# A change to a kernel

A Trainium2 kernel in raw Bass for eight cores. Each change is traced through the code before it is run; then its result is given, and at the end why.

## The inputs

From the reference program:

~~~python
kernel_name = 'mk_seq_preln_d1_jaxref_2048_1afed4'
def setup_inputs(seed: int = 0):
    np.random.seed(seed)
    _w = jnp.asarray
    def _L0_attn_setup():
        import jax, jax.numpy as jnp
        import numpy as np
        HEADS = 16
        key = jax.random.key(seed)
        ks = jax.random.split(key, 5)
        B, T, D = (2, 2048, 2048)
        s = 0.02
        return {'x': jax.random.normal(ks[0], (B, T, D), dtype=jnp.float32), 'Wq': jax.random.normal(ks[1], (D, D), dtype=jnp.float32) * s, 'Wk': jax.random.normal(ks[2], (D, D), dtype=jnp.float32) * s, 'Wv': jax.random.normal(ks[3], (D, D), dtype=jnp.float32) * s, 'Wo': jax.random.normal(ks[4], (D, D), dtype=jnp.float32) * s}
    _L0_attn_in = _L0_attn_setup()
    def _L0_ffn_setup():
        import jax, jax.numpy as jnp
        import numpy as np
        NORM_EPS = 1e-05
        def _quant_input(x):
            s = 127.0 / jnp.clip(jnp.max(jnp.abs(x), axis=-1, keepdims=True), 1e-05, None)
            return jnp.clip(jnp.round(x * s), -128.0, 127.0) / s
        def _rmsnorm(x, w, eps):
            return x * jax.lax.rsqrt(jnp.mean(x * x, axis=-1, keepdims=True) + eps) * w
        key = jax.random.key(seed)
        k0, k1, k2 = jax.random.split(key, 3)
        dim, hidden = (2048, 5632)
        x = jax.random.normal(k0, (4, 2048, dim), dtype=jnp.float32)
        w13 = jax.random.normal(k1, (2 * hidden, dim), dtype=jnp.float32) * 0.02
        w2 = jax.random.normal(k2, (dim, hidden), dtype=jnp.float32) * 0.02
        norm_w = jnp.ones((hidden,), dtype=jnp.float32)
        return {'x': x, 'w13': w13, 'w2': w2, 'norm_w': norm_w}
    _L0_ffn_in = _L0_ffn_setup()
    _d = {
        "L0_attn_x": _L0_attn_in["x"],
        "L0_attn_Wq": _L0_attn_in["Wq"],
        "L0_attn_Wk": _L0_attn_in["Wk"],
        "L0_attn_Wv": _L0_attn_in["Wv"],
        "L0_attn_Wo": _L0_attn_in["Wo"],
        "L0_ffn_w13": _L0_ffn_in["w13"],
        "L0_ffn_w2": _L0_ffn_in["w2"],
        "L0_ffn_norm_w": _L0_ffn_in["norm_w"],
    }
    _x0 = _d["L0_attn_x"]
    _d["L0_attn_x"] = jax.random.normal(jax.random.fold_in(jax.random.key(seed), 1), (4, 2048, 2048), dtype=_x0.dtype)
    del _x0
    return _d
~~~

## The kernel

This version passes the check below.

~~~python
import contextlib
import numpy as np
import concourse.bass as bass
import concourse.mybir as mybir
from concourse.alu_op_type import AluOpType
from concourse.bass_utils import run_bass_kernel_spmd
F32 = mybir.dt.float32
BF16 = mybir.dt.bfloat16
AF = mybir.ActivationFunctionType
AX = mybir.AxisListType
ADD = AluOpType.add
SUB = AluOpType.subtract
MUL = AluOpType.mult
MAXOP = AluOpType.max
EPS = 1e-5
MAGIC = 12582912.0
RSCALE = 1.0 / 32.0
T, D, H, F = 2048, 2048, 16, 5632
TQ = T // 2
NB = T // 128
NQB = TQ // 128
DC = D // 128
FB = F // 128
NP = FB // 11
ISC = 1.0 / float(np.sqrt(T))
KIB = 1024
BASE = 16512
STEPS = []
for _i in range(NQB):
    if _i < 4:
        STEPS.append((_i, _i * 128, 512))
    STEPS.append((_i, max(512, _i * 128), TQ))
NS = len(STEPS)
FIRST = [k for k in range(NS) if STEPS[k][1] == STEPS[k][0] * 128]
PRE = []
for _b in range(NB):
    PRE.append([("V", 0, _b)])
    for _s, _at in enumerate((5, 8, 12, 15)):
        if _b == _at:
            PRE[_b].append(("K", 0, _s))
            if _s < 2:
                PRE[_b].append(("Q", 0, _s))
MAIN = []
for _h in range(H):
    m = []
    if _h < H - 1:
        m += [("K", _h + 1, 0), ("K", _h + 1, 2), ("Q", _h + 1, 0),
              ("Q", _h + 1, 1), ("K", _h + 1, 1), ("K", _h + 1, 3)]
        if _h % 4 == 0:
            m.insert(1, ("S", _h // 4, 0))
        g = _h // 4
        if g < 3 and _h % 4 < 3:
            lo, hi = ((0, 6), (6, 11), (11, 16))[_h % 4]
            m += [("V", g + 1, b) for b in range(lo, hi)]
    else:
        m += [("O", 0, 0), ("O", 1, 0)]
    MAIN.append(m)
UNITS = {"V": 16, "K": 16, "Q": 16, "S": 14, "O": 15}
TILES = [x for seg in PRE for x in seg] + [x for m in MAIN for x in m]
INDEX = {x: n for n, x in enumerate(TILES)}
def last_index(kind, a):
    return max(n for x, n in INDEX.items() if x[0] == kind and x[1] == a)
def proj_bank(n):
    return n if n < 4 else n % 2
def fill_counts(h):
    total = sum(UNITS[x[0]] for x in MAIN[h])
    return [(k + 1) * total // NS - k * total // NS for k in range(NS)]
def tiles_done(h, k):
    upto = sum(fill_counts(h)[:k + 1])
    before = upto - fill_counts(h)[k]
    out, at = [], 0
    for x in MAIN[h]:
        at += UNITS[x[0]]
        if before < at <= upto:
            out.append(x)
    return out
FT = [(0, 0), (1, 0), (0, 1), (1, 1)]
for _f in range(2, FB - 4):
    FT += [(_f, 0), (_f, 1)]
FT += [(_f, 0) for _f in range(FB - 4, FB)] + [(_f, 1) for _f in range(FB - 4, FB)]
NT = len(FT)
LAST_OF_HALF = [max(t for t in range(NT) if FT[t][1] == hf) for hf in range(2)]
LAST_OF_FB = [max(t for t in range(NT) if FT[t][0] == fb) for fb in range(FB)]
def build_program():
    nc = bass.Bass("TRN2", target_bir_lowering=False)
    xt_d = nc.dram_tensor("xt", [T, D], F32, kind="ExternalInput").ap()
    wqk_d = nc.dram_tensor("wqk", [H, 128, 2 * D], F32, kind="ExternalInput").ap()
    wv_d = nc.dram_tensor("wv", [4, 128, DC * 512], F32, kind="ExternalInput").ap()
    wo_d = nc.dram_tensor("wo", [4, 128, DC * 512], F32, kind="ExternalInput").ap()
    w13_d = nc.dram_tensor("w13", [FB, 128, 2 * D], F32, kind="ExternalInput").ap()
    w2_d = nc.dram_tensor("w2", [4, 128, FB * 512], F32, kind="ExternalInput").ap()
    nw_d = nc.dram_tensor("nw", [128, FB], F32, kind="ExternalInput").ap()
    id_d = nc.dram_tensor("ident", [128, 128], F32, kind="ExternalInput").ap()
    mask_d = nc.dram_tensor("masks", [128, 256], F32, kind="ExternalInput").ap()
    out_d = nc.dram_tensor("out", [TQ, D], F32, kind="ExternalOutput").ap()
    x1sp_d = nc.dram_tensor("x1sp", [TQ, D], F32, kind="ExternalOutput").ap()
    def place(name, offset, cols, dtype):
        return nc.alloc_sbuf_tensor_at(name, [128, cols], dtype, offset=BASE + offset)
    identb = place("identb", 0, 128, BF16)
    identf = place("identf", 256, 128, F32)
    masks = place("masks_sb", 768, 256, F32)
    onesb = place("onesb", 1792, 128, BF16)
    onesf = place("onesf", 2048, 128, F32)
    ind = place("ind", 2560, 64, BF16)
    cnt = place("cnt", 2688, 8, F32)
    epsc = place("epsc", 2720, 1, F32)
    nw = place("nw_sb", 2752, FB, F32)
    nw2 = place("nw2", 3904, FB, F32)
    bst = [place(f"bst{i}", 2944 + 96 * i, 24, F32) for i in range(2)]
    vsuf = [place(f"vsuf{i}", 3136 + 128 * i, 32, F32) for i in range(2)]
    cols = place("cols", 3392, 128, F32)
    mv = [cols[:, 2 * i:2 * i + 2] for i in range(2)]
    sd = [cols[:, 4 + i:5 + i] for i in range(2)]
    rstd = [cols[:, 6 + i:7 + i] for i in range(2)]
    nmr = [cols[:, 8 + i:9 + i] for i in range(2)]
    mx1 = cols[:, 10:11]
    s1 = [cols[:, 12 + i:13 + i] for i in range(2)]
    rs1 = cols[:, 16:24]
    rs2 = cols[:, 24:32]
    t3 = cols[:, 32:40]
    mx4 = cols[:, 40:44]
    ss4 = cols[:, 44:48]
    ms4 = cols[:, 48:52]
    sd4 = cols[:, 52:56]
    ri4 = cols[:, 56:60]
    kap4 = cols[:, 60:64]
    mt4 = cols[:, 64:68]
    s24 = cols[:, 68:72]
    sc4 = cols[:, 72:76]
    lnx = place("lnx", 4 * KIB, DC * T, BF16)
    att = place("att", 68 * KIB, H * TQ, BF16)
    vt = [place("vt0", 100 * KIB, NB * 512, BF16), place("vt1", 132 * KIB, NB * 512, BF16)]
    wv = place("wv_sb", 116 * KIB, DC * 512, BF16)
    wqk = [place(f"wqk{i}", (148 + 8 * i) * KIB, 2 * D, BF16) for i in range(2)]
    qf = [place(f"qf{i}", (164 + 2 * i) * KIB, TQ, BF16) for i in range(2)]
    kf = [place(f"kf{i}", (168 + 4 * i) * KIB, T, BF16) for i in range(2)]
    pvu = [place(f"pvu{i}", (176 + 2 * i) * KIB, 512, F32) for i in range(2)]
    zs = [place(f"zs{i}", (180 + 2 * i) * KIB, 512, F32) for i in range(2)]
    rz = [place(f"rz{i}", (184 + 2 * i) * KIB, 512, F32) for i in range(2)]
    eb = [place(f"eb{i}", (188 + 2 * i) * KIB, 1024, BF16) for i in range(3)]
    xin = [place(f"xin{i}", (68 + 8 * i) * KIB, D, F32) for i in range(3)]
    xhat = [place(f"xhat{i}", (92 + 4 * i) * KIB, D, BF16) for i in range(2)]
    wo = [place("wo0", 100 * KIB, DC * 512, BF16), place("wo1", 116 * KIB, DC * 512, BF16),
          place("wo2", 36 * KIB, DC * 512, BF16), place("wo3", 52 * KIB, DC * 512, BF16)]
    xqfm = place("xqfm", 4 * KIB, DC * TQ, BF16)
    x1s = [place(f"x1s{i}", (148 + 8 * i) * KIB, D, F32) for i in range(3)]
    yb = place("yb", 132 * KIB, D, F32)
    xq = [place(f"xq{i}", (140 + 4 * i) * KIB, D, BF16) for i in range(2)]
    arena = place("arena", 36 * KIB, FB * TQ, BF16)
    mxacc = place("mxacc", 124 * KIB, TQ, F32)
    sqacc = place("sqacc", 128 * KIB, TQ, F32)
    slab = [place(f"slab{i}", o * KIB, 2 * D, BF16) for i, o in enumerate((194, 186, 132, 140))]
    rt = [place(f"rt{i}", (172 + 2 * i) * KIB, 512, F32) for i in range(2)]
    ut = [place(f"ut{i}", (176 + 2 * i) * KIB, 512, F32) for i in range(2)]
    sq = [place(f"sq{i}", (180 + 2 * i) * KIB, 512, F32) for i in range(2)]
    sbc = place("sbc", 202 * KIB, TQ, F32)
    dg = place("dg", 170 * KIB, 512, F32)
    zt = [place(f"zt{i}", (194 + 2 * i) * KIB, 512, F32) for i in range(3)]
    w2s = [place(f"w2s{i}", o * KIB, 11 * 512, BF16)
           for i, o in enumerate((148, 4, 124, 172, 159, 15, 135, 183))]
    ot = [place(f"ot{i}", o * KIB, 512, F32)
          for i, o in enumerate((26, 28, 30, 32, 34, 146, 200, 170))]
    es = contextlib.ExitStack()
    PS = es.enter_context(nc.psum_tensor("PS", [128, 4096], F32))
    PSb = PS[:].bitcast(BF16)
    sem = lambda name: es.enter_context(nc.semaphore(name))
    def bank(b, w=512):
        return PS[:, b * 512: b * 512 + w]
    d_const = sem("d_const")
    d_constb = sem("d_constb")
    d_x = [sem(f"d_x{i}") for i in range(3)]
    d_wv0 = [sem(f"d_wv0{i}") for i in range(4)]
    d_wv = sem("d_wv")
    d_x0 = [sem(f"d_x0{i}") for i in range(4)]
    d_wqk = [sem(f"d_wqk{i}") for i in range(2)]
    d_wo = [sem(f"d_wo{i}") for i in range(4)]
    d_xr = [sem(f"d_xr{i}") for i in range(3)]
    d_sp = [sem(f"d_sp{i}") for i in range(3)]
    d_w13 = [sem(f"d_w13{i}") for i in range(4)]
    d_w2 = [sem(f"d_w2{i}") for i in range(8)]
    d_x1r = [sem(f"d_x1r{i}") for i in range(8)]
    d_out = [sem(f"d_out{i}") for i in range(8)]
    g_acc = sem("g_acc")
    a_sd = sem("a_sd")
    a_xh = sem("a_xh")
    a_pj = sem("a_pj")
    a_exp = sem("a_exp")
    a_sd2 = sem("a_sd2")
    a_y = sem("a_y")
    a_z = sem("a_z")
    a_r = sem("a_r")
    a_sq = sem("a_sq")
    a_sd4 = sem("a_sd4")
    v_const = sem("v_const")
    v_stat = sem("v_stat")
    v_rs = sem("v_rs")
    v_ev = sem("v_ev")
    v_mask = sem("v_mask")
    v_pvu = sem("v_pvu")
    v_att = sem("v_att")
    v_wo = sem("v_wo")
    v_st2 = sem("v_st2")
    v_rs2 = sem("v_rs2")
    v_s1 = sem("v_s1")
    v_xqr = sem("v_xqr")
    v_xq = sem("v_xq")
    v_u = sem("v_u")
    v_g = sem("v_g")
    v_mx = sem("v_mx")
    v_ms = sem("v_ms")
    v_dg = sem("v_dg")
    v_bc = sem("v_bc")
    v_q = sem("v_q")
    v_o = sem("v_o")
    p_t = sem("p_t")
    p_pj = sem("p_pj")
    p_s = sem("p_s")
    p_pv = sem("p_pv")
    p_wo = sem("p_wo")
    p_t2 = sem("p_t2")
    p_f = sem("p_f")
    p_st = sem("p_st")
    p_bc = sem("p_bc")
    p_o = sem("p_o")
    p_w2 = sem("p_w2")
    NPASS = 4
    AHEAD, FIRST_RUN, LAST_RUN = 10, 4, 11
    def out_tile(idx):
        p, b = divmod(idx, 8)
        return 2 * (p // 2) + b // 4, (p % 2) * 4 + b % 4
    def pass_order(p):
        if p == 0:
            order = [(f, b) for f in range(AHEAD) for b in range(4)]
            order += [(f, b) for f in range(AHEAD) for b in (4, 5)]
            order += [(f, b) for f in range(AHEAD) for b in (6, 7)]
        else:
            order = [(f, b) for b in range(8) for f in range(FIRST_RUN)]
        order += [(f, b) for f in range(AHEAD if p == 0 else FIRST_RUN, FB - LAST_RUN)
                  for b in range(8)]
        return order + [(f, b) for b in range(8) for f in range(FB - LAST_RUN, FB)]
    blk = es.enter_context(nc.Block())
    @blk.sync
    def sync_program(sy):
        for e in range(4):
            sy.dma_start(xin[0][:, e * 512:e * 512 + 512], xt_d[0:128, e * 512:e * 512 + 512]
                         ).then_inc(d_x0[e], 16)
        for b in range(1, NB):
            if b >= 3:
                sy.wait_ge(a_xh, b - 2)
            if b == 4:
                sy.dma_start(identf[:], id_d[:]).then_inc(d_const, 16)
                sy.dma_start(masks[:], mask_d[:]).then_inc(d_const, 16)
                sy.dma_start(nw[:], nw_d[:]).then_inc(d_const, 16)
            sy.dma_start(xin[b % 3][:], xt_d[b * 128:(b + 1) * 128, :]).then_inc(d_x[b % 3], 16)
        sy.wait_ge(p_pj, max(last_index("K", H - 1), last_index("Q", H - 1)) + 1)
        for tc in range(2):
            sy.dma_start(x1s[tc][:], xt_d[tc * 128:(tc + 1) * 128, :]).then_inc(d_xr[tc], 16)
        sy.wait_ge(p_s, H * NS)
        sy.dma_start(x1s[2][:], xt_d[256:384, :]).then_inc(d_xr[2], 16)
        for tc in range(NQB):
            sy.wait_ge(v_wo, 4 * tc + 4)
            sy.dma_start(x1sp_d[tc * 128:(tc + 1) * 128, :], x1s[tc % 3][:]).then_inc(d_sp[tc % 3], 16)
            if tc + 3 < NQB:
                sy.wait_ge(a_y, tc + 1)
                sy.wait_ge(d_sp[tc % 3], 16 * (tc // 3 + 1))
                sy.dma_start(x1s[tc % 3][:], xt_d[(tc + 3) * 128:(tc + 4) * 128, :]
                             ).then_inc(d_xr[tc % 3], 16)
        for i in range(3):
            sy.wait_ge(d_sp[i], 16 * len(range(i, NQB, 3)))
        sy.wait_ge(p_f, 2 * NT)
        for p in range(NPASS):
            for i in range(8):
                e, tc = out_tile(8 * p + i)
                if p >= 1:
                    sy.wait_ge(d_out[i], 16 * p)
                elif i == 7:
                    sy.wait_ge(p_bc, 2)
                sy.dma_start(ot[i][:], x1sp_d[tc * 128:(tc + 1) * 128, e * 512:(e + 1) * 512]
                             ).then_inc(d_x1r[i], 16)
            for i in range(8):
                e, tc = out_tile(8 * p + i)
                sy.wait_ge(v_o, 8 * p + i + 1)
                sy.dma_start(out_d[tc * 128:(tc + 1) * 128, e * 512:(e + 1) * 512], ot[i][:]
                             ).then_inc(d_out[i], 16)
        for i in range(8):
            sy.wait_ge(d_out[i], 16 * NPASS)
    @blk.gpsimd
    def gpsimd_program(g):
        g.dma_start(identb[:], id_d[:]).then_inc(d_constb, 16)
        for q in range(4):
            if q == 0:
                g.wait_ge(d_x0[1], 16)
            elif q < 3:
                g.wait_ge(d_x[q], 16)
            g.dma_start(wv[:, q * 2048:(q + 1) * 2048],
                        wv_d[0][:, q * 2048:(q + 1) * 2048]).then_inc(d_wv0[q], 16)
        g.wait_ge(d_x[0], 16)
        g.dma_start(wqk[0][:], wqk_d[0]).then_inc(d_wqk[0], 16)
        g.wait_ge(p_pj, 8)
        g.dma_start(wqk[1][:], wqk_d[1]).then_inc(d_wqk[1], 16)
        g.wait_ge(p_pj, last_index("V", 0) + 1)
        g.dma_start(wv[:], wv_d[1]).then_inc(d_wv, 16)
        for h in range(2, H):
            g.wait_ge(p_pj, max(last_index("K", h - 2), last_index("Q", h - 2)) + 1)
            g.dma_start(wqk[h % 2][:], wqk_d[h]).then_inc(d_wqk[h % 2], 16)
            if h in (4, 8):
                g.wait_ge(p_pj, last_index("V", h // 4) + 1)
                g.dma_start(wv[:], wv_d[h // 4 + 1]).then_inc(d_wv, 16)
            if h == 12:
                g.wait_ge(p_pj, last_index("V", 3) + 1)
                g.dma_start(wo[1][:], wo_d[1]).then_inc(d_wo[1], 16)
            if h == 13:
                g.wait_ge(p_pv, 12 * NS)
                g.dma_start(wo[0][:], wo_d[0]).then_inc(d_wo[0], 16)
        g.wait_ge(p_pj, max(last_index("K", H - 1), last_index("Q", H - 1)) + 1)
        g.dma_start(wo[2][:], wo_d[2]).then_inc(d_wo[2], 16)
        g.dma_start(wo[3][:], wo_d[3]).then_inc(d_wo[3], 16)
        g.wait_ge(p_pv, H * NS)
        g.dma_start(slab[0][:], w13_d[0]).then_inc(d_w13[0], 16)
        g.wait_ge(v_att, 2 * H)
        g.dma_start(slab[1][:], w13_d[1]).then_inc(d_w13[1], 16)
        g.wait_ge(p_t2, 2 * NQB)
        g.dma_start(slab[2][:], w13_d[2]).then_inc(d_w13[2], 16)
        g.dma_start(slab[3][:], w13_d[3]).then_inc(d_w13[3], 16)
        def load_w2(q, el, k):
            g.dma_start(w2s[4 * el + k][:], w2_d[2 * q + el][:, k * 5632:(k + 1) * 5632]
                        ).then_inc(d_w2[4 * el + k], 16)
        for t, (fb, hf) in enumerate(FT):
            g.wait_ge(a_sq, t + 1)
            acc = sqacc[:, hf * 512:hf * 512 + 512]
            if fb == 0:
                g.tensor_copy(acc, sq[t % 2][:]).then_inc(g_acc, 1)
            else:
                g.wait_ge(g_acc, t)
                g.tensor_tensor(acc, acc, sq[t % 2][:], op=ADD).then_inc(g_acc, 1)
            for nxt in range(4, FB):
                if LAST_OF_FB[nxt - 4] == t:
                    g.wait_ge(p_f, 2 * t + 2)
                    g.dma_start(slab[nxt % 4][:], w13_d[nxt]).then_inc(d_w13[nxt % 4], 16)
            if t in (40, 44):
                el = (t - 40) // 4
                g.wait_ge(v_xq, 2 * NQB)
                for i in range(3):
                    g.wait_ge(d_sp[i], 16 * len(range(i, NQB, 3)))
                load_w2(0, el, 0)
        g.wait_ge(p_f, 2 * NT)
        load_w2(0, 0, 1)
        load_w2(0, 1, 1)
        load_w2(0, 1, 2)
        g.wait_ge(p_st, 2)
        load_w2(0, 0, 2)
        g.wait_ge(g_acc, NT)
        g.wait_ge(v_mx, NT)
        load_w2(0, 0, 3)
        load_w2(0, 1, 3)
        for k in range(4):
            for el in range(2):
                if k < 3:
                    g.wait_ge(p_w2, 2 * k + el + 1)
                else:
                    g.wait_ge(p_o, 8 + 4 * el + 4)
                load_w2(1, el, k)
    @blk.tensor
    def tensor_program(t):
        def project(n):
            kind, a, b = TILES[n]
            pb = proj_bank(n)
            if n in (4, 5):
                t.wait_ge(a_pj, n - 3)
            elif n >= 6:
                t.wait_ge(a_pj, n - 1)
            if kind == "V":
                if a > 0:
                    t.wait_ge(d_wv, 16 * a)
                else:
                    t.wait_ge(v_ev, 2 * b + 2)
                for c in range(DC):
                    if a == 0 and c % 4 == 0:
                        t.wait_ge(d_wv0[c // 4], 16)
                    ins = t.matmul(bank(pb), lnx[:, c * T + b * 128:c * T + b * 128 + 128],
                                   wv[:, c * 512:c * 512 + 512], start=(c == 0), stop=(c == DC - 1))
                    if c == DC - 1:
                        ins.then_inc(p_pj, 1)
                    yield
            elif kind in ("K", "Q"):
                t.wait_ge(d_wqk[a % 2], 16 * (a // 2 + 1))
                if a == 0:
                    t.wait_ge(v_ev, 8 * b + 8)
                w0 = D if kind == "K" else 0
                for c in range(DC):
                    ins = t.matmul(bank(pb), wqk[a % 2][:, w0 + c * 128:w0 + c * 128 + 128],
                                   lnx[:, c * T + b * 512:c * T + b * 512 + 512],
                                   start=(c == 0), stop=(c == DC - 1))
                    if c == DC - 1:
                        ins.then_inc(p_pj, 1)
                    yield
            elif kind == "S":
                t.wait_ge(a_pj, last_index("V", a) + 1)
                k = 0
                for hh in range(4):
                    for i in range(1, NQB):
                        for blkno in (i, NQB + i):
                            ins = t.matmul(PS[:, pb * 512 + hh * 8:pb * 512 + hh * 8 + 8],
                                           vt[a % 2][:, blkno * 512 + hh * 128:blkno * 512 + hh * 128 + 128],
                                           ind[:, i * 8:i * 8 + 8],
                                           start=(k == 0), stop=(k == 55), skip_group_check=True)
                            k += 1
                            if k == 56:
                                ins.then_inc(p_pj, 1)
                            if k % 4 == 0:
                                yield
            else:
                t.wait_ge(d_wo[a], 16)
                t.wait_ge(v_att, 2 * (H - 2) + 1)
                for c in range(DC - 1):
                    t.matmul(bank(pb), att[:, c * TQ:c * TQ + 128],
                             wo[a][:, c * 512:c * 512 + 512], start=(c == 0), stop=False)
                    yield
        def transposes1(b):
            t.wait_ge(a_xh, b + 1)
            if b >= 2:
                t.wait_ge(v_ev, 2 * b - 2)
            for half in range(2):
                bo = (4 + 2 * (b % 2) + half) * 1024
                for i in range(8):
                    c = half * 8 + i
                    ins = t.transpose(PSb[:, bo + i * 128:bo + i * 128 + 128],
                                      xhat[b % 2][:, c * 128:c * 128 + 128], identb[:])
                ins.then_inc(p_t, 1)
        t.wait_ge(d_constb, 16)
        t.wait_ge(v_const, 1)
        transposes1(0)
        side = [project(b) for b in range(4)]
        for q in range(4):
            for b in range(4):
                for _ in range(4):
                    next(side[b])
                if q == 0 and b < 3:
                    transposes1(b + 1)
            if q == 2:
                transposes1(4)
        n = 4
        for b in range(4, NB):
            if b + 1 < NB:
                transposes1(b + 1)
            for _ in PRE[b]:
                for _u in project(n):
                    pass
                n += 1
        def fill_stream(first):
            for m in range(first, len(TILES)):
                yield from project(m)
        stream = fill_stream(n)
        for h in range(H):
            hh, vb = h % 4, vt[(h // 4) % 2]
            for k, (i, lo, hi) in enumerate(STEPS):
                K = h * NS + k
                w = hi - lo
                half = lo // 512
                if k == 0:
                    t.wait_ge(a_pj, max(last_index("K", h), last_index("Q", h)) + 1)
                    if h % 4 == 0:
                        t.wait_ge(a_pj, last_index("V", h // 4) + 1)
                t.wait_ge(a_exp, K)
                t.matmul(bank(2, w), kf[h % 2][:, i * 128:i * 128 + 128],
                         qf[h % 2][:, lo:hi], start=True, stop=True)
                t.matmul(bank(3, w), kf[h % 2][:, TQ + i * 128:TQ + i * 128 + 128],
                         qf[h % 2][:, lo:hi], start=True, stop=True).then_inc(p_s, 1)
                for _ in range(fill_counts(h)[k]):
                    next(stream)
                t.wait_ge(a_exp, K + 1)
                if i == 0 and h >= 1:
                    t.wait_ge(v_pvu, 2 * h - 1 + half)
                o0 = lo - half * 512
                last = (i == (3 if half == 0 else 7))
                e = eb[K % 3]
                for x in range(2):
                    t.matmul(PS[:, (4 + half) * 512 + o0:(4 + half) * 512 + o0 + w],
                             vb[:, (x * NQB + i) * 512 + hh * 128:(x * NQB + i) * 512 + hh * 128 + 128],
                             e[:, x * 512:x * 512 + w], start=(i == 0 and x == 0), stop=(last and x == 1))
                for x in range(2):
                    ins = t.matmul(PS[:, (6 + half) * 512 + o0:(6 + half) * 512 + o0 + w],
                                   onesb[:], e[:, x * 512:x * 512 + w],
                                   start=(i == 0 and x == 0), stop=(last and x == 1))
                ins.then_inc(p_pv, 1)
        def transposes2(tc):
            t.wait_ge(v_xqr, tc + 1)
            if tc >= 2:
                t.wait_ge(v_xq, 2 * tc - 2)
            else:
                t.wait_ge(v_pvu, 2 * H)
            for half in range(2):
                bo = (4 + 2 * (tc % 2) + half) * 1024
                for i in range(8):
                    c = half * 8 + i
                    ins = t.transpose(PSb[:, bo + i * 128:bo + i * 128 + 128],
                                      xq[tc % 2][:, c * 128:c * 128 + 128], identb[:])
                ins.then_inc(p_t2, 1)
        for tc in range(NQB):
            for e in range(4):
                n = tc * 4 + e
                t.wait_ge(d_wo[e], 16)
                if n in (2, 3):
                    t.wait_ge(a_exp, H * NS)
                if n >= 4:
                    t.wait_ge(v_wo, n - 3)
                for c in range(DC - 1 if n < 2 else 0, DC):
                    if c == DC - 1:
                        t.wait_ge(v_att, 2 * H - 1 if tc < 4 else 2 * H)
                    elif c == 0:
                        t.wait_ge(v_att, 2 * H - 3 if tc < 4 else 2 * H - 2)
                    ins = t.matmul(bank(n % 4), att[:, c * TQ + tc * 128:c * TQ + tc * 128 + 128],
                                   wo[e][:, c * 512:c * 512 + 512], start=(c == 0), stop=(c == DC - 1))
                ins.then_inc(p_wo, 1)
            if 1 <= tc < NQB - 1:
                transposes2(tc - 1)
        def stats_transposes(hf, b0):
            t.wait_ge(v_mx, LAST_OF_HALF[hf] + 1)
            for j in range(4):
                t.transpose(PS[:, b0 * 512 + j * 128:b0 * 512 + j * 128 + 128],
                            mxacc[:, hf * 512 + j * 128:hf * 512 + j * 128 + 128], identf[:])
            t.wait_ge(g_acc, LAST_OF_HALF[hf] + 1)
            for j in range(4):
                ins = t.transpose(PS[:, (b0 + 1) * 512 + j * 128:(b0 + 1) * 512 + j * 128 + 128],
                                  sqacc[:, hf * 512 + j * 128:hf * 512 + j * 128 + 128], identf[:])
            ins.then_inc(p_st, 1)
        def broadcast(hf, b0):
            t.wait_ge(v_dg, hf + 1)
            t.matmul(bank(b0), onesf[:], dg[:], start=True, stop=True).then_inc(p_bc, 1)
        t.wait_ge(d_const, 48)
        for ti, (fb, hf) in enumerate(FT):
            b0 = 2 * (ti % 4)
            t.wait_ge(d_w13[fb % 4], 16 * (fb // 4 + 1))
            t.wait_ge(v_xq, NQB if hf == 0 else 2 * NQB)
            if ti < 2:
                t.wait_ge(v_wo, 4 * NQB - 2 + 2 * ti)
            elif ti < 4:
                t.wait_ge(v_xq, 2 * NQB)
            else:
                t.wait_ge(a_r, ti - 3)
                t.wait_ge(v_u, ti - 3)
            if ti == NT - 1:
                t.wait_ge(v_bc, 1)
            for x in range(2):
                for c in range(DC):
                    ins = t.matmul(bank(b0 + x), slab[fb % 4][:, x * D + c * 128:x * D + c * 128 + 128],
                                   xqfm[:, c * TQ + hf * 512:c * TQ + hf * 512 + 512],
                                   start=(c == 0), stop=(c == DC - 1))
                    if ti == 0 and x == 0 and c == 7:
                        transposes2(NQB - 2)
                    if ti == 1 and x == 1 and c == 7:
                        transposes2(NQB - 1)
                ins.then_inc(p_f, 1)
            if ti == NT - 4:
                stats_transposes(0, 6)
            if ti == NT - 3:
                broadcast(0, 6)
        for p in range(NPASS):
            hf = p % 2
            begun, pieces = set(), set()
            for f, b in pass_order(p):
                slot = 4 * (b // 4) + f // 11
                if slot not in pieces:
                    pieces.add(slot)
                    t.wait_ge(d_w2[slot], 16 * (p // 2 + 1))
                if b not in begun:
                    begun.add(b)
                    if p >= 1:
                        t.wait_ge(v_o, 8 * (p - 1) + b + 1)
                    elif b < 6:
                        t.wait_ge(a_r, NT - 3 + b // 2)
                        t.wait_ge(v_u, NT - 3 + b // 2)
                    else:
                        t.wait_ge(v_bc, 2)
                if p < 2 and (b in (0, 4, 6) or f < FIRST_RUN):
                    t.wait_ge(v_q, hf * FB + f + 1)
                j = b % 4
                ins = t.matmul(bank(b),
                               arena[:, f * TQ + hf * 512 + j * 128:f * TQ + hf * 512 + j * 128 + 128],
                               w2s[slot][:, (f % 11) * 512:(f % 11) * 512 + 512],
                               start=(f == 0), stop=(f == FB - 1))
                if f == FB - 1:
                    ins.then_inc(p_o, 1)
                elif p == 1 and f % 11 == 10 and j == 3:
                    ins.then_inc(p_w2, 1)
                if p == 0 and (f, b) == (5, 3):
                    stats_transposes(1, 6)
                if p == 0 and (f, b) == (5, 5):
                    broadcast(1, 6)
    @blk.scalar
    def scalar_program(s):
        def evacuate(x):
            kind, a, b = x
            n = INDEX[x]
            pb = proj_bank(n)
            s.wait_ge(p_pj, n + 1)
            if kind == "V":
                s.activation(vt[a % 2][:, b * 512:b * 512 + 512], bank(pb), AF.Copy).then_inc(a_pj, 1)
            elif kind == "K":
                s.activation(kf[a % 2][:, b * 512:b * 512 + 512], bank(pb), AF.Copy).then_inc(a_pj, 1)
            elif kind == "Q":
                s.activation(qf[a % 2][:, b * 512:b * 512 + 512], bank(pb), AF.Copy).then_inc(a_pj, 1)
            else:
                if a >= 2:
                    s.wait_ge(v_pvu, 8 * (a - 1))
                s.activation(vsuf[a % 2][:], bank(pb, 32), AF.Copy).then_inc(a_pj, 1)
        s.wait_ge(v_const, 1)
        s.activation(cols[:, 124:125], epsc[:], AF.Sqrt)
        for b in range(NB + 2):
            if b < NB:
                s.wait_ge(v_stat, b + 1)
                s.activation(sd[b % 2], mv[b % 2][:, 1:2], AF.Sqrt, bias=epsc[:]).then_inc(a_sd, 1)
                s.wait_ge(v_rs, b + 1)
                if b >= 2:
                    s.wait_ge(p_t, 2 * b - 2)
                s.activation(xhat[b % 2][:], xin[b % 3][:], AF.Identity, bias=nmr[b % 2],
                             scale=rstd[b % 2]).then_inc(a_xh, 1)
            for c in range(0, 4) if b == 5 else range(b - 2, b - 1) if b >= 6 else ():
                for x in PRE[c]:
                    evacuate(x)
        for h in range(H):
            for k, (i, lo, hi) in enumerate(STEPS):
                K = h * NS + k
                w = hi - lo
                s.wait_ge(p_s, K + 1)
                if k in FIRST:
                    s.wait_ge(v_mask, h * NQB + i + 1)
                if K >= 3:
                    s.wait_ge(p_pv, K - 2)
                src = PS[:, 1024:2048].rearrange("p (x w) -> p x w", x=2)[:, :, 0:w]
                dst = eb[K % 3][:].rearrange("p (x w) -> p x w", x=2)[:, :, 0:w]
                s.activation(dst, src, AF.Exp, scale=ISC).then_inc(a_exp, 1)
                if h < H - 1:
                    for x in tiles_done(h, k):
                        evacuate(x)
        for tc in range(NQB):
            s.wait_ge(v_st2, tc + 1)
            s.activation(sd[tc % 2], mv[tc % 2][:, 1:2], AF.Sqrt, bias=epsc[:]).then_inc(a_sd2, 1)
            s.wait_ge(v_rs2, tc + 1)
            if tc >= 1:
                s.wait_ge(v_xqr, tc)
            s.activation(yb[:], x1s[tc % 3][:], AF.Identity, bias=nmr[tc % 2],
                         scale=rstd[tc % 2]).then_inc(a_y, 1)
            s.wait_ge(v_s1, tc + 1)
            s.activation(yb[:], yb[:], AF.Copy, scale=s1[tc % 2]).then_inc(a_z, 1)
        def square(ti):
            fb, hf = FT[ti]
            s.wait_ge(v_g, ti + 1)
            if ti >= 2:
                s.wait_ge(g_acc, ti - 1)
                s.wait_ge(v_mx, ti - 1)
            s.activation(sq[ti % 2][:], arena[:, fb * TQ + hf * 512:fb * TQ + hf * 512 + 512],
                         AF.Square).then_inc(a_sq, 1)
        for ti in range(NT):
            s.wait_ge(p_f, 2 * ti + 1)
            if ti >= 2:
                s.wait_ge(v_g, ti - 1)
            s.activation(rt[ti % 2][:], bank(2 * (ti % 4)), AF.Relu, scale=RSCALE).then_inc(a_r, 1)
            if ti >= 1:
                square(ti - 1)
            if ti == NT - 4:
                s.wait_ge(v_ms, 1)
                s.activation(mt4, mx4, AF.Sqrt)
                s.activation(sd4, ms4, AF.Sqrt, bias=epsc[:]).then_inc(a_sd4, 1)
        square(NT - 1)
        s.wait_ge(v_ms, 2)
        s.activation(mt4, mx4, AF.Sqrt)
        s.activation(sd4, ms4, AF.Sqrt, bias=epsc[:]).then_inc(a_sd4, 1)
    @blk.vector
    def vector_program(v):
        lnx3 = lnx[:].rearrange("p (c w) -> p c w", w=T)
        v.memset(epsc[:], EPS)
        v.memset(onesb[:], 1.0)
        v.memset(onesf[:], 1.0)
        v.memset(ind[:], 0.0)
        v.drain()
        for i in range(1, NQB):
            v.memset(ind[:, i * 8:i * 8 + i], 1.0)
        for j in range(NQB):
            v.memset(cnt[:, j:j + 1], 128.0 * (NB - 2 - 2 * j))
        v.drain()
        v.memset(cols[:, 126:128], 0.0).then_inc(v_const, 1)
        def evac_t1(b):
            for half in range(2):
                v.wait_ge(p_t, 2 * b + half + 1)
                bo = (4 + 2 * (b % 2) + half) * 1024
                v.tensor_copy(lnx3[:, half * 8:half * 8 + 8, b * 128:b * 128 + 128],
                              PSb[:, bo:bo + 1024].rearrange("p (c w) -> p c w", w=128)).then_inc(v_ev, 1)
        def moments(x, i, landed):
            for e in range(4):
                landed(e)
                v.bn_stats(bst[i][:, 6 * e:6 * e + 6], x[:, e * 512:e * 512 + 512])
            v.drain()
            return v.bn_aggr(mv[i], bst[i][:])
        def shift_scale(i):
            v.reciprocal(rstd[i], sd[i])
            v.drain()
            return v.scalar_tensor_tensor(nmr[i], mv[i][:, 0:1], -1.0, rstd[i], op0=MUL, op1=MUL)
        for b in range(NB):
            if b >= 2:
                v.wait_ge(a_xh, b - 1)
            if b == 0:
                moments(xin[0], 0, lambda e: v.wait_ge(d_x0[e], 16)).then_inc(v_stat, 1)
            else:
                v.wait_ge(d_x[b % 3], 16 * (b // 3 + (b % 3 > 0)))
                moments(xin[b % 3], b % 2, lambda e: None).then_inc(v_stat, 1)
            if b >= 1:
                evac_t1(b - 1)
            v.wait_ge(a_sd, b + 1)
            shift_scale(b % 2).then_inc(v_rs, 1)
        evac_t1(NB - 1)
        v.wait_ge(d_const, 48)
        v.tensor_tensor(nw2[:], nw[:], nw[:], op=MUL)
        def head_sums(h, half):
            g = h // 4
            last = 6 if half == 0 else NS - 1
            v.wait_ge(p_pv, h * NS + last + 1)
            if h % 4 == 0:
                v.wait_ge(a_pj, INDEX[("S", g, 0)] + 1)
            suf = vsuf[g % 2][:, (h % 4) * 8 + half * 4:(h % 4) * 8 + half * 4 + 4]
            v.tensor_tensor(pvu[half][:].rearrange("p (j w) -> p j w", w=128),
                            bank(4 + half).rearrange("p (j w) -> p j w", w=128),
                            suf.unsqueeze(2).to_broadcast([128, 4, 128]), op=ADD)
            v.tensor_tensor(zs[half][:].rearrange("p (j w) -> p j w", w=128),
                            bank(6 + half).rearrange("p (j w) -> p j w", w=128),
                            cnt[:, half * 4:half * 4 + 4].unsqueeze(2).to_broadcast([128, 4, 128]),
                            op=ADD).then_inc(v_pvu, 1)
        def head_recip(half, piece):
            if piece == 0:
                v.drain()
            v.reciprocal(rz[half][:, piece * 256:piece * 256 + 256],
                         zs[half][:, piece * 256:piece * 256 + 256])
        def head_out(h, half):
            v.drain()
            v.tensor_tensor(att[:, h * TQ + half * 512:h * TQ + half * 512 + 512],
                            pvu[half][:], rz[half][:], op=MUL).then_inc(v_att, 1)
        mask3 = masks[:].rearrange("p (x w) -> p x w", x=2)
        for h in range(H):
            for k, (i, lo, hi) in enumerate(STEPS):
                if k not in FIRST:
                    continue
                v.wait_ge(p_s, h * NS + k + 1)
                s3 = PS[:, 1024:2048].rearrange("p (x w) -> p x w", x=2)[:, :, 0:128]
                v.tensor_tensor(s3, s3, mask3, op=MUL).then_inc(v_mask, 1)
                if i == 0 and h >= 1:
                    head_sums(h - 1, 1)
                elif i in (1, 2) and h >= 1:
                    head_recip(1, i - 1)
                elif i == 3 and h >= 1:
                    head_out(h - 1, 1)
                elif i == 4:
                    head_sums(h, 0)
                elif i in (5, 6):
                    head_recip(0, i - 5)
                elif i == 7:
                    head_out(h, 0)
        head_sums(H - 1, 1)
        head_recip(1, 0)
        head_recip(1, 1)
        head_out(H - 1, 1)
        def evac_t2(tc):
            xq3 = xqfm[:].rearrange("p (c w) -> p c w", w=TQ)
            for half in range(2):
                v.wait_ge(p_t2, 2 * tc + half + 1)
                bo = (4 + 2 * (tc % 2) + half) * 1024
                v.tensor_copy(xq3[:, half * 8:half * 8 + 8, tc * 128:tc * 128 + 128],
                              PSb[:, bo:bo + 1024].rearrange("p (c w) -> p c w", w=128)).then_inc(v_xq, 1)
        def row_scale(tc):
            v.wait_ge(a_y, tc + 1)
            v.reduce_max(mx1, yb[:], axis=AX.X, apply_absolute_value=True)
            v.drain()
            v.tensor_scalar(rs1[:, tc:tc + 1], mx1, EPS, 1.0 / 127.0, op0=MAXOP, op1=MUL)
            v.drain()
            v.reciprocal(s1[tc % 2], rs1[:, tc:tc + 1]).then_inc(v_s1, 1)
        def round_row(tc):
            v.wait_ge(a_z, tc + 1)
            if tc >= 2:
                v.wait_ge(p_t2, 2 * tc - 2)
            v.tensor_scalar(xq[tc % 2][:], yb[:], MAGIC, MAGIC, op0=ADD, op1=SUB).then_inc(v_xqr, 1)
        for tc in range(NQB):
            x1 = x1s[tc % 3]
            for e in range(4):
                n = tc * 4 + e
                v.wait_ge(p_wo, n + 1)
                v.wait_ge(d_xr[tc % 3], 16 * (tc // 3 + 1))
                v.tensor_tensor(x1[:, e * 512:e * 512 + 512], bank(n % 4),
                                x1[:, e * 512:e * 512 + 512], op=ADD).then_inc(v_wo, 1)
                if tc >= 1 and e == 0:
                    row_scale(tc - 1)
                if tc >= 1 and e == 1:
                    round_row(tc - 1)
                v.wait_ge(v_wo, n + 1)
                v.bn_stats(bst[tc % 2][:, 6 * e:6 * e + 6], x1[:, e * 512:e * 512 + 512])
            v.drain()
            v.bn_aggr(mv[tc % 2], bst[tc % 2][:]).then_inc(v_st2, 1)
            v.wait_ge(a_sd2, tc + 1)
            shift_scale(tc % 2).then_inc(v_rs2, 1)
            if tc >= 1:
                evac_t2(tc - 1)
        row_scale(NQB - 1)
        round_row(NQB - 1)
        v.drain()
        v.tensor_tensor(t3, rs1, rs1, op=MUL)
        v.drain()
        v.scalar_tensor_tensor(t3, t3, 1.0 / (RSCALE * RSCALE), rs1, op0=MUL, op1=MUL)
        def gate(ti):
            fb, hf = FT[ti]
            g0 = arena[:, fb * TQ + hf * 512:fb * TQ + hf * 512 + 512]
            v.wait_ge(a_r, ti + 1)
            v.wait_ge(p_f, 2 * ti + 2)
            v.tensor_tensor(ut[ti % 2][:], bank(2 * (ti % 4) + 1), rt[ti % 2][:], op=MUL).then_inc(v_u, 1)
            if ti >= 1 and ti - 1 != LAST_OF_HALF[0]:
                peak(ti - 1)
            v.wait_ge(v_u, ti + 1)
            v.tensor_tensor(g0, ut[ti % 2][:], rt[ti % 2][:], op=MUL).then_inc(v_g, 1)
        def peak(ti):
            fb, hf = FT[ti]
            acc = mxacc[:, hf * 512:hf * 512 + 512]
            v.wait_ge(a_sq, ti + 1)
            if fb == 0:
                v.tensor_scalar(acc, sq[ti % 2][:], nw2[:, 0:1], None, op0=MUL).then_inc(v_mx, 1)
            else:
                v.wait_ge(v_mx, ti)
                v.scalar_tensor_tensor(acc, sq[ti % 2][:], nw2[:, fb:fb + 1], acc,
                                       op0=MUL, op1=MAXOP).then_inc(v_mx, 1)
        def scales(hf, b0):
            h4 = slice(hf * 4, hf * 4 + 4)
            v.wait_ge(p_st, hf + 1)
            v.reduce_max(mx4, bank(b0).rearrange("p (j w) -> p j w", w=128), axis=AX.X)
            v.reduce_sum(ss4, bank(b0 + 1).rearrange("p (j w) -> p j w", w=128), axis=AX.X)
            v.drain()
            v.scalar_tensor_tensor(ms4, ss4, 1.0 / F, t3[:, h4], op0=MUL, op1=MUL)
            v.drain()
            v.tensor_tensor(ms4, ms4, t3[:, h4], op=MUL).then_inc(v_ms, 1)
            v.wait_ge(a_sd4, hf + 1)
            v.reciprocal(ri4, sd4)
            v.drain()
            v.tensor_tensor(kap4, t3[:, h4], ri4, op=MUL)
            v.drain()
            v.tensor_tensor(mt4, mt4, kap4, op=MUL)
            v.drain()
            v.tensor_scalar(rs2[:, h4], mt4, EPS, 1.0 / 127.0, op0=MAXOP, op1=MUL)
            v.drain()
            v.reciprocal(s24, rs2[:, h4])
            v.drain()
            v.tensor_tensor(sc4, kap4, s24, op=MUL)
            v.drain()
            if hf == 1:
                v.wait_ge(p_bc, 1)
            for j in range(4):
                ins = v.tensor_scalar(dg[:, j * 128:j * 128 + 128], identf[:], sc4[:, j:j + 1], None, op0=MUL)
            ins.then_inc(v_dg, 1)
        def spread(hf, b0):
            v.wait_ge(p_bc, hf + 1)
            v.tensor_copy(sbc[:, hf * 512:hf * 512 + 512], bank(b0)).then_inc(v_bc, 1)
        nq = [0]
        def quantize(hf, f0, f1):
            for f in range(f0, f1 + 1):
                g0 = lambda x: arena[:, x * TQ + hf * 512:x * TQ + hf * 512 + 512]
                if f < f1:
                    v.scalar_tensor_tensor(zt[(hf * FB + f) % 3][:], g0(f), nw[:, f:f + 1],
                                           sbc[:, hf * 512:hf * 512 + 512], op0=MUL, op1=MUL)
                if f > f0:
                    v.drain()
                    v.tensor_scalar(g0(f - 1), zt[(hf * FB + f - 1) % 3][:], MAGIC, MAGIC,
                                    op0=ADD, op1=SUB).then_inc(v_q, 1)
                    nq[0] += 1
        def result(idx):
            tc = out_tile(idx)[1]
            v.wait_ge(p_o, idx + 1)
            v.wait_ge(d_x1r[idx % 8], 16 * (idx // 8 + 1))
            v.scalar_tensor_tensor(ot[idx % 8][:], bank(idx % 8), rs2[:, tc:tc + 1],
                                   ot[idx % 8][:], op0=MUL, op1=ADD).then_inc(v_o, 1)
        gate(0)
        evac_t2(NQB - 1)
        for ti in range(1, NT - 4):
            gate(ti)
        peak(LAST_OF_HALF[0])
        gate(NT - 4)
        scales(0, 6)
        gate(NT - 3)
        spread(0, 6)
        v.wait_ge(v_bc, 1)
        quantize(0, 0, 4)
        gate(NT - 2)
        quantize(0, 4, 8)
        gate(NT - 1)
        peak(NT - 1)
        quantize(0, 8, AHEAD)
        scales(1, 6)
        quantize(0, AHEAD, 12)
        spread(1, 6)
        quantize(0, 12, FB)
        v.wait_ge(v_bc, 2)
        quantize(1, 0, 8)
        for idx in range(8):
            result(idx)
        quantize(1, 8, FB)
        for idx in range(8, 8 * NPASS):
            result(idx)
    es.close()
    return nc
_PROG = []
def _get_prog():
    if not _PROG:
        _PROG.append(build_program())
    return _PROG[0]
def make_inputs(x, Wq, Wk, Wv, Wo, w13, w2, norm_w, n_cores=8):
    def rows_to_partitions(w, n):
        c = w.shape[0] // 128
        return np.ascontiguousarray(
            w.reshape(c, 128, w.shape[1] // n, n).transpose(2, 1, 0, 3)
        ).reshape(w.shape[1] // n, 128, c * n)
    wqk = np.ascontiguousarray(np.concatenate(
        [rows_to_partitions(Wq, 128), rows_to_partitions(Wk, 128)], axis=2))
    wv = rows_to_partitions(Wv, 512)
    wo = rows_to_partitions(Wo, 512)
    w13t = np.asarray(w13).T
    w13p = np.ascontiguousarray(np.concatenate(
        [rows_to_partitions(w13t[:, :F], 128), rows_to_partitions(w13t[:, F:], 128)], axis=2))
    w2p = rows_to_partitions(np.asarray(w2).T, 512)
    nw = np.ascontiguousarray(np.asarray(norm_w).reshape(FB, 128).T)
    ident = np.eye(128, dtype=np.float32)
    tri = np.triu(np.ones((128, 128), dtype=np.float32))
    in_maps, perms = [], []
    for c in range(n_cores):
        b, hb = c // 2, c % 2
        mine = [2 * j + hb for j in range(NQB)]
        other = [2 * j + (1 - hb) for j in range(NQB)]
        perm = np.concatenate([np.arange(g * 128, g * 128 + 128) for g in mine + other])
        perms.append(perm)
        mzz = np.full((128, 128), 0.0 if hb == 0 else 1.0, dtype=np.float32)
        in_maps.append({
            "xt": np.ascontiguousarray(x[b][perm]), "wqk": wqk, "wv": wv, "wo": wo,
            "w13": w13p, "w2": w2p, "nw": nw, "ident": ident,
            "masks": np.ascontiguousarray(np.concatenate([tri, mzz], axis=1)),
        })
    return in_maps, perms
def kernel(L0_attn_x, L0_attn_Wq, L0_attn_Wk, L0_attn_Wv, L0_attn_Wo,
           L0_ffn_w13, L0_ffn_w2, L0_ffn_norm_w):
    x = np.asarray(L0_attn_x, np.float32)
    prog = _get_prog()
    in_maps, perms = make_inputs(
        x, np.asarray(L0_attn_Wq, np.float32), np.asarray(L0_attn_Wk, np.float32),
        np.asarray(L0_attn_Wv, np.float32), np.asarray(L0_attn_Wo, np.float32),
        np.asarray(L0_ffn_w13, np.float32), np.asarray(L0_ffn_w2, np.float32),
        np.asarray(L0_ffn_norm_w, np.float32))
    res = run_bass_kernel_spmd(prog, in_maps, core_ids=list(range(8)))
    out = np.empty(x.shape, dtype=np.float32)
    for c in range(8):
        b = c // 2
        out[b][perms[c][:TQ]] = np.asarray(res.results[c]["out"], np.float32)
    return out
~~~

## The check

Each version is built for the chip and then run in the instruction-level simulator with its race detector on. The run must end, and the outputs must be finite and agree with the reference within bounds. A version can fail by a data race, a semaphore race, a deadlock, NaN or inf, wrong values, a read of memory that it has not written, or a refusal by the build. The simulator fills memory that was never written with NaN and refuses most reads of bytes that still belong to an earlier tile.

## Change 1, to the kernel above

~~~diff
--- before.py
+++ after.py
@@ -35,7 +35,7 @@
 PRE = []
 for _b in range(NB):
     PRE.append([("V", 0, _b)])
-    for _s, _at in enumerate((5, 8, 12, 15)):
+    for _s, _at in enumerate((6, 9, 12, 15)):
         if _b == _at:
             PRE[_b].append(("K", 0, _s))
             if _s < 2:
@@ -437,16 +437,17 @@
                     next(side[b])
                 if q == 0 and b < 3:
                     transposes1(b + 1)
-            if q == 2:
-                transposes1(4)
+        transposes1(4)
         n = 4
         for b in range(4, NB):
-            if b + 1 < NB:
+            if 6 <= b < NB - 1:
                 transposes1(b + 1)
             for _ in PRE[b]:
                 for _u in project(n):
                     pass
                 n += 1
+            if b < 6:
+                transposes1(b + 1)
         def fill_stream(first):
             for m in range(first, len(TILES)):
                 yield from project(m)
~~~

### Trace

1. The diff, by hunk.
 - Hunk 1: `enumerate((5, 8, 12, 15))` becomes `(6, 9, 12, 15)`. In `PRE`, K and Q slice 0 move from block 5 to 6, and slice 1 from 8 to 9. This reaches `TILES`, `INDEX`, `proj_bank`, `p_pj` and `a_pj`.
 - Hunk 2: `transposes1(4)` leaves the `q == 2` test and follows the whole q loop. `transposes1(5)` and `transposes1(6)` move behind the projections of blocks 4 and 5. Banks 4-7, `p_t`, `v_ev` and `a_xh` are touched.

2. New numbering. V0-V6 are 0-6, K0 is 7, Q0 8, V7 9, V8 10, V9 11, K1 12, Q1 13, V10 14, V11 15, V12 16, K2 17, V13-V15 18-20, K3 21. There are still 22 tiles, so `fill_stream(n)` starts at 22. The tensor loop walks `PRE[b]` in this order, and the scalar loop evacuates `PRE[0..3]` at b=5 and `PRE[b-2]` from 6 to 17, in the same order. Counts on `p_pj` and `a_pj` therefore agree with `INDEX`.

3. Is each transpose issued once? Block 0 comes first, 1-3 in q=0, 4 after the loop, 5 after V4, 6 after V5. `6 <= b < NB - 1` gives 7 at b=6 through 15 at b=14. Sixteen, in ascending order, which the `p_t` counts need.

4. Can the late `transposes1(4)` stall the q loop? V3 needs `v_ev` 8, from `evac_t1(3)` in the vector trip b=4. That needs `p_t` 8 and `a_xh` 3, both from blocks up to 3. The wv quarters wait only on early x loads. The loop ends without block 4. The transpose then needs `a_xh` 5 (`v_rs` 5 and `p_t` 6) and `v_ev` 6; all are reachable.

5. Does V4 before `transposes1(5)` close a cycle? V4 waits for `a_pj` 1 and `v_ev` 10. The latter is `evac_t1(4)` in vector trip 5, fed by `p_t` 10, already issued. That trip then sets `v_rs` 6; scalar makes xhat 5 with `p_t` 8 and evacuates V0-V3, whose `p_pj` 4 is done. Nothing there needs transpose 5. Transpose 5 next asks for `a_xh` 6 and `v_ev` 8, both met.

6. V5 waits for `a_pj` 2 and `v_ev` 12. `evac_t1(5)` runs in vector trip 6 after `a_xh` 5, on `p_t` 12, issued just before V5. Transpose 6 needs `a_xh` 7: `v_rs` 7 follows that evacuation, and `p_t` 10 is present. No cycle.

7. Block 6 starts with transpose 7, needing `a_xh` 8. Scalar first evacuates V4 on `p_pj` 5, then xhat 7 needs `v_rs` 8, behind `evac_t1(6)` and `p_t` 14. Transpose 6 is issued. V6 needs `a_pj` 5 (V4). K0 needs `a_pj` 6, V5 after xhat 7. Q0 needs `a_pj` 7, V6 after xhat 8; xhat 8 needs `evac_t1(7)`, and transpose 7 is ahead of V6 in the queue. This moved Q0 wait closes.

8. Middle and last trips. At b=9, transpose 10 precedes V9; K1 needs `a_pj` 11 (V8, after xhat 10), Q1 needs 12 (V9, after xhat 11, which needs transpose 10). At b=12, K2 needs 16 (V11, after xhat 13, transpose 12). At b=15, V15 needs `a_pj` 19 (V13, index 18, after xhat 15) and K3 needs 20 (V14, scalar trip 16). All reachable.

9. Can a PSUM bank be overwritten early? V4 takes bank 0 after `a_pj` 1, V5 bank 1 after 2. From n=6, bank n%2 was used by n-2, and `a_pj` n-1 proves tile n-2 evacuated. K0 at n=7 takes bank 1 after V5. Transpose b reuses the banks of b-2, guarded by `v_ev` 2b-2. The Trainium skill makes the bank × quadrant the unit of collision; projections use banks 0-3, transposes 4-7.

10. Are lnx slices ready? K0 and Q0 wait for `v_ev` 8, K1 and Q1 for 16. `xhat` reuse still waits on `p_t` 2b-2.

11. The literal `g.wait_ge(p_pj, 8)` once meant Q0 done and now means K0 done. It guards `wqk[1]` at 156-164 KiB; xin, xhat, vt0, wv, vt1, wqk[0] and lnx lie elsewhere, so it only paces. `wqk[0]` reload uses `last_index`, 21, behind Q0, Q1 and K3.

12. Attention entry: banks 4-7 are free since V15 waited for `v_ev` 32; banks 2-3 since `a_pj` 22. Accumulation order within each tile is unchanged, so values hold. The riskiest place is V4 and V5 ahead of transposes 5 and 6; it closes because `v_ev` 10 and 12 rest on transposes already queued. The forecast is a pass.

Verdict before the run: it passes the check (chance of passing: 95 in 100).

### Result

The version passed the check. It also gave the right result on a Trainium2 chip.

## Why change 1 passed

A near version deadlocked:

~~~text
DeadlockException: Deadlock detected!
simulate(): machine quiescent with 5 timeline(s) still parked — deadlock:
  Core 0: PE waits for ACT, ACT waits for DVE, DVE waits for PE.
  Core 0: PE is stuck at I-1032 (EventSemaphore, just before kernel.py:391): a_pj (Sem157) is 5 and must be >= 6. ACT I-11640 (Activation, kernel.py:599) would add 1, but comes 4 instructions after I-11636, where ACT is stuck; 158 more instructions would add to it.
[cut]
~~~

From that version to this one:

~~~diff
--- before.py
+++ after.py
@@ -36,5 +36,5 @@
 for _b in range(NB):
     PRE.append([("V", 0, _b)])
-    for _s, _at in enumerate((5, 8, 12, 15)):
+    for _s, _at in enumerate((6, 9, 12, 15)):
         if _b == _at:
             PRE[_b].append(("K", 0, _s))
~~~

The risk is the edge between "transposes after the projections" (`if b < 6:`) and "transposes before" (`if 6 <= b < NB - 1:`), because scalar evacuates block c only after `xhat` of block c+2.

The line that keeps it right is `enumerate((6, 9, 12, 15))`. K0 and Q0 fall in block 6, where transpose 7 is queued first. Q0 is tile 8 and waits for `a_pj` 7, the evacuation of V6. That follows xhat 8, which needs `v_rs` 9, then `evac_t1(7)`, then `p_t` 16 from transpose 7, already ahead on the queue.

With `(5, 8, 12, 15)`, block 5 holds V5, K0 and Q0, and transpose 6 stands behind them. Q0 is tile 7 and waits for `a_pj` 6, V5's evacuation after xhat 7. That xhat needs `v_rs` 8, which vector issues after `evac_t1(6)` and its `p_t` 14, from transpose 6 behind Q0.

The message agrees: PE stuck with `a_pj` 5 needing 6, ACT on DVE, DVE on PE. I-11636 is likely `s.wait_ge(v_rs, b + 1)` at b=7, since the evacuation I-11640 comes four instructions later.

The rule is from the code: each engine's program waits in order, so a wait must not depend on work queued behind it.

The trace in hindsight. The forecast was right. Step 7 decided it: Q0's wait for `a_pj` 7 rests on xhat 8 and `evac_t1(7)`, and "transpose 7 is ahead of V6 in the queue". Steps 5 and 6 close the two blocks whose transposes moved behind their projections.

Step 12 ranks V4 and V5 as the riskiest place, while the near version broke at Q0, which step 7 had already closed.

The pass settles the deadlock doubts of steps 4 to 8 in the simulator, and the correct result on Trainium2 supports the ordering there. No step rested on left-out lines or a guess.

To carry over. When a producer such as a transpose moves behind other work on an in-order queue, follow each wait of that work through the other engines, and count the bank-reuse waits with every tile placed in that block, not the first tile alone.
